# A change to a kernel

A Trainium2 kernel in raw Bass. Each change is traced through the code before it is run; then its result is given, and at the end why.

## The inputs

From the reference program:

~~~python
kernel_name = 'mk_prb_d1_jaxref_r4_88d2cc'
~~~

The reference program's inputs, by name, type and shape:

~~~text
L0_attn_x: float32 [16, 512, 256]
L0_attn_Wq: float32 [256, 256]
L0_attn_Wk: float32 [256, 256]
L0_attn_Wv: float32 [256, 256]
L0_attn_Wo: float32 [256, 256]
L0_attn_qn_w: float32 [16]
L0_attn_kn_w: float32 [16]
L0_ffn_centroids: float32 [8, 256]
L0_ffn_ln_g: float32 [256]
L0_ffn_ln_b: float32 [256]
L0_ffn_w1: float32 [8, 256, 1024]
L0_ffn_b1: float32 [8, 1024]
L0_ffn_w2: float32 [8, 1024, 256]
L0_ffn_b2: float32 [8, 256]
~~~

## The kernel

This version passes the check below. Parts that the changes do not touch are left out, as marked.

~~~python
import numpy as np
import concourse.bass as bass
from concourse import mybir
from contextlib import ExitStack
F32 = mybir.dt.float32
F32R = mybir.dt.float32r
BF16 = mybir.dt.bfloat16
I32 = mybir.dt.int32
U32 = mybir.dt.uint32
ALU = mybir.AluOpType
ACT = mybir.ActivationFunctionType
AX = mybir.AxisListType
B, N, D = 16, 512, 256
H, DH = 16, 16
E, F = 8, 1024
T = B * N
C = T // E
P = 128
NT = T // P
# ... lines 20 to 23 left out
RMS_EPS = float(np.finfo(np.float32).eps)
LOWEST = float(np.finfo(np.float32).min)
SCALE = DH ** -0.5
SAFE_BOUND = 60.0
BITS = 3
CAND = 2 ** BITS - 1
LOW_BITS = 14
HIGH_STEPS = (32 - LOW_BITS) // BITS
LOW_STEPS = -(-LOW_BITS // BITS)
STEPS = HIGH_STEPS + LOW_STEPS
UNIT = 2.0 ** (LOW_BITS + 1)
START = -2.0 ** (31 - LOW_BITS) * UNIT
TAKEN = -2.0 ** 21 * UNIT
STEP = [UNIT * 2.0 ** (BITS * i) for i in reversed(range(HIGH_STEPS))] + [2.0 ** (BITS * i) for i in reversed(range(LOW_STEPS))]
# ... lines 38 to 46 left out
ROUNDS = STEPS + 1
COLS = NT // PERIODS
HOT = 4
ORDER = ROUTE + (E - 1) * ROUNDS + 2
# ... lines 51 to 83 left out
def routed(at):
    ex, i = divmod(at - ROUTE, ROUNDS)
    return (ex, i) if 0 <= ex < E else (None, None)
# ... lines 87 to 97 left out
    return {ORDER: (0, 1), ORDER + 1: (2, 3, 4), ORDER + 2: (5, 6, 7)}.get(at, ())
def attention_and_routing(nc, a, out, k, ctx):
    x_batch = a["x"].rearrange("b (c p) d -> b p c d", p=P)
    out_batch = out.rearrange("(b c p) d -> b p c d", c=CH, p=P)
    parts_dram = nc.dram_tensor("parts", (2, 2, 2, P, N), F32, kind="Internal").ap()
    shift_dram = nc.dram_tensor("shifts", (2, 32, P), F32, kind="Internal").ap()
    def sb(name, shape, dt=F32):
        return ctx.enter_context(nc.sbuf_tensor(name, shape, dt))
    def sb2(name, shape, dt, later):
        with nc.sbuf_tensor(name, shape, dt) as first:
            pass
        return first, sb(f"{name}_{later[0]}", shape, later[1])
    def ps(name, shape):
        return ctx.enter_context(nc.psum_tensor(name, shape, F32))
    def sem(name):
        return ctx.enter_context(nc.semaphore(name))
    ctx.enter_context(nc.allow_low_precision(reason="integers of at most P are exact in bfloat16"))
    w_act = {n: [sb2(f"w{n}{i}", [P, KD, D], F32R, ("act", F32)) for i in range(2)] for n in "qk"}
    w = {n: [sb(f"w{n}{i}", [P, KD, D], F32R) for i in range(2)] for n in "vo"}
    for n in "qk":
        w[n] = [first for first, _ in w_act[n]]
    qk_row = sb("qk_row", [P, 2, DH])
    wq_row = sb("wq_row", [P, DH])
    qk_col = sb("qk_col", [P, 2])
    wq_col = sb("wq_col", [P, 1])
    flag_f = sb("flag_f", [1, 1])
    flag = sb("flag", [1, 1], I32)
    eps_rms = sb("eps_rms", [P, 1])
    cent = sb("cent", [P, KD, E])
    centg = sb("centg", [P, KD, 32])
    oc = sb("oc", [P, E])
    xb = [sb(f"xb{i}", [P, CH, D]) for i in range(XB)]
    st = [sb(f"st{i}", [P, CH, 6]) for i in range(2)]
    mv = [sb(f"mv{i}", [P, CH, 2]) for i in range(2)]
    veps = [sb(f"veps{i}", [P, CH]) for i in range(2)]
    rstd = [sb(f"rstd{i}", [P, CH]) for i in range(2)]
    var2 = [sb(f"var2{i}", [P, CH]) for i in range(2)]
    rstd2 = [sb(f"rstd2{i}", [P, CH]) for i in range(2)]
    xT_w1 = [sb2(f"xT{2 + i}", [P, KD, N], F32, ("w1", F32R)) for i in range(4)]
    xT = [sb(f"xT{i}", [P, KD, N]) for i in range(XRING) if not 2 <= i < 6]
    xT[2:2] = [first for first, _ in xT_w1]
    sT = sb("sT", [P, CH, 32])
    sm = sb("sm", [P, CH, E])
    xh = [sb(f"xh{i}", [P, KD, N], F32R) for i in range(2)]
    xl = [sb(f"xl{i}", [P, KD, N], F32R) for i in range(2)]
    raw_nT = [sb2(f"raw{u}", [P, 2, N], F32, ("nT", F32R)) for u in range(2)]
    raw = [first for first, _ in raw_nT]
    sq = sb("sq", [P, 2, N])
    ssq = sb("ssq", [P, 64])
    lg = sb("lg", [P, 64])
    rs = [sb(f"rs{u}", [P, 64]) for u in range(2)]
    full = sb("full", [P, 2, N])
    hi = sb("hi", [P, 2, N], F32R)
    lo = sb("lo", [P, 2, N], F32R)
    stack = {n: [sb(f"st{n}{u}", [P, 4, N], F32R) for u in range(2)] for n in "qk"}
    v1, v1_hid = sb2("v1", [P, CH, H, VW], F32, ("hid", F32R))
    v = [sb("v0", [P, CH, H, VW]), v1]
    prob_hid = [sb2(f"prob{2 + i}", [P, 2, N], F32, ("hid", F32R)) for i in range(4)]
    prob = [sb(f"prob{i}", [P, 2, N]) for i in range(2)] + [first for first, _ in prob_hid]
    oT_hid = [sb2(f"oT{i}", [P, 16, 32], F32, ("hid", F32R)) for i in range(2)]
    oT = [first for first, _ in oT_hid]
    rden = [sb(f"rden{i}", [P, 16]) for i in range(2)]
    otok = sb("otok", [P, 16, 32])
    onf = sb("onf", [P, N])
    onh = sb("onh", [P, 2, N], F32R)
    onl = sb("onl", [P, 2, N], F32R)
    ao = [sb(f"ao{i}", [P, 2, D]) for i in range(2)]
    mx = sb("mx", [P, 4, 2, CH])
    sh = [sb(f"sh{i}", [32, P], F32R) for i in range(2)]
    shf = sb("shf", [32, P])
    scores = sb("scores", [P, E, NT])
    tokens = sb("tokens", [P, NT])
    ones_h = sb("ones_h", [P, P], BF16)
# ... lines 171 to 177 stand in the diff
    gt = sb("gt", [P, NT], BF16)
    gt_cnt = sb("gt_cnt", [P, 1], BF16)
    eq = sb("eq", [P, NT], BF16)
# ... lines 181 to 192 stand in the diff
    slot_p = sb("slot_p", [P, NT], BF16)
    slot_t = sb("slot_t", [P, NT], BF16)
    iota = sb("iota", [P, P])
    iota_h = sb("iota_h", [P, NT], BF16)
    S = [ps(f"S{i}", [P, 2, N]) for i in range(2)]
    pv = ps("pv", [P, N])
    W = [ps(f"W{i}", [P, N]) for i in range(2)]
    R = ps("R", [P, N])
    c_w = {n: sem(f"c_load_{n}") for n in "qkvo"}
    c_const, c_hi, c_lo, c_wq, c_flag, c_gain, c_offb, c_oc, c_ocs, c_dve, c_pool, c_below, c_pv = (
        sem(f"c_{n}") for n in ("const", "hi", "lo", "wq", "flag", "gain", "offb", "oc", "ocs", "dve", "pool", "below", "pv"))
    c_xh = [sem(f"c_xh{m}") for m in range(2)]
    c_x0, c_ssq, c_lg, c_rs, c_col, c_stack = (sem(f"c_{n}") for n in ("x0", "ssq", "lg", "rs", "col", "stack"))
    s_x = [sem(f"s_x{i}") for i in range(XB)]
    s_bn, s_mv, s_ve, s_rstd, s_v2, s_rstd2, s_xn, s_turn, s_xT, s_sc, s_sT, s_sm, s_score, s_xh, s_xl = (
        sem(f"s_{n}") for n in ("bn", "mv", "ve", "rstd", "v2", "rstd2", "xn", "turn", "xT", "sc", "sT", "sm", "score", "xh", "xl"))
    s_proj, s_raw, s_sq, s_ssq, s_lg, s_rs, s_rk, s_rsq, s_rq, s_full, s_hi, s_lo = (
        sem(f"s_{n}") for n in ("proj", "raw", "sq", "ssq", "lg", "rs", "rk", "rsq", "rq", "full", "hi", "lo"))
    s_part = {(n, part): sem(f"s_part_{n}_{part}") for n in "qk" for part in ("hi", "lo")}
    s_stack = [sem(f"s_stack{u}") for u in range(2)]
    s_vp, s_v, s_qk, s_exp, s_pv, s_oT, s_rden, s_otok, s_on, s_onh, s_onl, s_wo, s_ao = (
        sem(f"s_{n}") for n in ("vp", "v", "qk", "exp", "pv", "oT", "rden", "otok", "on", "onh", "onl", "wo", "ao"))
# ... lines 215 to 223 stand in the diff
                     for i in range(HOT)] for j in range(2))
    hot_p, hot_t = ([h.rearrange("p (t q s) -> p t q s", t=COLS // 2, s=2) for h in hs] for hs in (hot_p, hot_t))
    hot_e = [xb[0][:, i, :].bitcast(BF16).rearrange("p (t q s) -> p t q s", t=COLS // 2, s=2) for i in range(2)]
# ... lines 227 to 233 stand in the diff
            e.wait_ge(s_turn, 2 * (m - XB) + 2)
        e.dma_start(xb[m % XB][:, :, :], x_batch[m]).then_inc(s_x[m % XB], 16)
    def load_first_x(e, half):
        at = slice(2 * half, 2 * half + 2)
        e.dma_start(xb[0][:, at, :], x_batch[0][:, at, :]).then_inc((s_x[0], c_x0)[half], 16)
    def put_part(e, nb, u, n, part):
        i = "qk".index(n)
        done = 2 * (2 * nb + u) + (1 if n == "k" else 2)
        e.wait_ge(s_hi if part == "hi" else s_lo, done)
        if nb and part == "hi" and n == "k":
            e.wait_ge(s_stack[u], 96 * nb)
        e.dma_start(parts_dram[u, i, ("hi", "lo").index(part)],
                    (hi if part == "hi" else lo)[:, i, :].bitcast(F32)).then_inc(s_part[n, part], 16)
    def put_parts(e, nb, u):
        for n in "kq":
            put_part(e, nb, u, n, "hi")
            put_part(e, nb, u, n, "lo")
    def stack_rows(e, u, n, part, r, pairs=slice(0, 4), done=None):
        src = parts_dram[u, "qk".index(n), part].rearrange("(p e) n -> e p n", e=2 * DH)
        e.dma_start(stack[n][u][r:P:4, pairs, :].bitcast(F32), src[:, pairs, :]).then_inc(done or s_stack[u], 16)
    def get_stack(e, nb, u):
        if nb:
            e.wait_ge(s_qk, HS * (nb - 1) + 16 * u + 16)
        half = 16 * (2 * nb + u + 1)
        e.wait_ge(s_part["k", "hi"], half)
        stack_rows(e, u, "k", 0, 0)
        stack_rows(e, u, "k", 0, 2)
        e.wait_ge(s_part["k", "lo"], half)
        stack_rows(e, u, "k", 1, 1)
        e.wait_ge(s_part["q", "hi"], half)
        stack_rows(e, u, "q", 0, 0)
        stack_rows(e, u, "q", 0, 1)
        e.wait_ge(s_part["q", "lo"], half)
        stack_rows(e, u, "q", 1, 2)
    def first_stack(e):
        now, then = slice(0, 2), slice(2, 4)
        put_part(e, 0, 0, "k", "hi")
        put_part(e, 0, 0, "k", "lo")
        e.wait_ge(c_pool, 1)
        e.wait_ge(s_part["k", "hi"], 16)
        stack_rows(e, 0, "k", 0, 0, now, c_stack)
        stack_rows(e, 0, "k", 0, 2, now, c_stack)
        e.wait_ge(s_part["k", "lo"], 16)
        stack_rows(e, 0, "k", 1, 1, now, c_stack)
        e.wait_ge(c_dve, 1)
        e.wait_ge(s_part["q", "hi"], 16)
        stack_rows(e, 0, "q", 0, 0, now, c_stack)
        stack_rows(e, 0, "q", 0, 1, now, c_stack)
        e.wait_ge(s_part["q", "lo"], 16)
        stack_rows(e, 0, "q", 1, 2, now, c_stack)
        stack_rows(e, 0, "k", 0, 0, then)
        stack_rows(e, 0, "k", 0, 2, then)
        stack_rows(e, 0, "k", 1, 1, then)
        stack_rows(e, 0, "q", 0, 0, then)
        stack_rows(e, 0, "q", 0, 1, then)
        stack_rows(e, 0, "q", 1, 2, then)
    def shift_sync(e, n, u):
        at = [(i, h, 64 * h + 4 * i + 3) for i in range(2) for h in range(2)]
        src = [shift_dram[i].rearrange("(p e c) q -> e p (c q)", e=2, c=CH) for i in range(2)]
        e.dma_start(shift_dram.rearrange("i r (a b) -> (i r a) b", b=NT), zero[:, :]).then_inc(g_zero, 16)
        e.wait_ge(g_zero, 80 * n + 16)
        for i, h, row in at:
            e.dma_start(stack["q"][u][row:row + 1, :, :].bitcast(F32), src[i][h:h + 1]).then_inc(g_zero, 16)
        e.wait_ge(g_zero, 80 * (n + 1))
        e.wait_ge(g_shl, n + 1)
        for i in range(2):
            e.dma_start(shift_dram[i], sh[i][:, :].bitcast(F32)).then_inc(g_out, 16)
        e.wait_ge(g_out, 32 * (n + 1))
        for i, h, row in at:
            e.dma_start(stack["q"][u][row:row + 1, :, :].bitcast(F32), src[i][h:h + 1]).then_inc(g_in, 16)
        e.wait_ge(g_in, 64 * (n + 1))
    def sync_program(e, x):
        load_first_x(e, 0)
        for dst, src in ((k["ident"][:, :], a["ident"]), (cent[:, :, :], a["centroids"]),
                         (k["gain"][:, :], a["ln_g"]), (k["offset"][:, :], a["ln_b"]), (qk_row[:, :, :], a["qk_row"]),
                         (qk_col[:, :], a["qk_col"]),
                         (tokens[:, :], a["tokens"]), (cand[:, :, :], a["cand"]), (iota[:, :], a["iota"])):
# ... lines 311 to 332 left out
    def turn_x(e, m, d):
# ... lines 334 to 338 left out
        to = S[m][:, d, :] if m < 2 else R[:, :]
# ... lines 340 to 342 left out
    def score_x(e, m):
# ... lines 344 to 348 left out
        for d in range(KD):
            for j in range(4):
                ins = e.matmul(R[32 * j:32 * j + 32, 0:P], centg[:, d, :],
# ... lines 352 to 434 left out
    def route_tensor(e, ex, i):
        if i == 0 and ex:
            if ex < E - 1:
                e.wait_ge(r_pc, STEPS * ex + 1)
            else:
                e.wait_ge(r_last, 1)
            e.matmul(R[:, NT:2 * NT], below[:, :], sel[:, :], start=True, stop=True)
            e.matmul(R[:, 2 * NT:3 * NT], ones_h[:, :], sel[:, :], start=True, stop=True).then_inc(r_rank, 1)
        if ex == E - 1:
            e.matmul(R[:, 3 * NT:4 * NT], below[:, :], sel_last[:, :], start=True, stop=True)
            e.matmul(R[:, 4 * NT:5 * NT], ones_h[:, :], sel_last[:, :], start=True, stop=True).then_inc(r_rank, 1)
        elif i < STEPS:
            e.wait_ge(r_pc, STEPS * ex + i + 1)
            e.matmul(R[:, 0:CAND], ones_h[:, :], part_cnt[:, :], start=True, stop=True).then_inc(r_cnt, 1)
        else:
            e.wait_ge(r_ch, 3 * ex + 3)
            e.matmul(R[:, 0:1], ones_h[:, :], gt_cnt[:, :], start=True, stop=True)
            e.matmul(R[:, NT:2 * NT], below[:, :], eq[:, :], start=True, stop=True)
            e.matmul(R[:, 2 * NT:3 * NT], ones_h[:, :], eq[:, :], start=True, stop=True).then_inc(r_tie, 1)
    def order_tensor(e, i):
        e.wait_ge(r_hot, i + 1)
        for t in range(COLS):
            ins = e.matmul(R[:, 0:2 * NT], hot_p[i % HOT][:, t // 2, :, t % 2], hot_t[i % HOT][:, t // 2, :, t % 2],
                           start=(i == 0 and t == 0), stop=(i == PERIODS - 1 and t == COLS - 1))
        ins.then_inc(r_order, 1)
    def tensor_program(e, x):
# ... lines 461 to 476 left out
        for d in range(KD):
            ins = e.matmul(pv[:, 0:E], offb[:, d, :], cent[:, d, :], start=(d == 0), stop=(d == KD - 1))
# ... lines 479 to 489 left out
        for b in range(B):
            nb = b + 1
            for kk in range(PERIODS):
# ... lines 493 to 512 left out
                if scored(at - 3) is not None:
# ... lines 514 to 531 left out
                if scored(at - 1) is not None:
                    turn_x(e, scored(at - 1), 0)
                if scored(at - 2) is not None:
                    turn_x(e, scored(at - 2), 1)
                ex, i = routed(at)
                if ex is not None and (ex < E - 1 or i == 0):
# ... lines 538 to 549 left out
    def evict_xT(e, m, d):
# ... lines 551 to 553 left out
        e.activation(xT[m % XRING][:, d, :], R[:, :], ACT.Copy).then_inc(s_xT, 1)
# ... lines 555 to 565 left out
    def first_inverse_rms(e, n):
        at = slice(32 * n, 32 * n + 32)
        summed, logs, done = (c_ssq, c_lg, c_rs) if n else (s_ssq, s_lg, s_rs)
        e.wait_ge(summed, 1)
        e.activation(lg[:, at], ssq[:, at], ACT.Ln, bias=eps_rms[:, 0:1], scale=1.0 / DH).then_inc(logs, 1)
# ... lines 571 to 576 left out
    def inverse_rms(e, nb, u):
# ... lines 578 to 581 left out
        e.activation(lg[:, :], ssq[:, :], ACT.Ln, bias=eps_rms[:, 0:1], scale=1.0 / DH).then_inc(s_lg, 1)
# ... lines 583 to 599 left out
    def scalar_program(e, x):
# ... lines 601 to 623 left out
        for b in range(B):
            nb = b + 1
            for kk in range(PERIODS):
                at = PERIODS * b + kk
                if scored(at - 2) is not None:
                    evict_xT(e, scored(at - 2), 0)
                if scored(at - 3) is not None:
# ... lines 631 to 650 left out
    def moments(e, m):
# ... lines 652 to 666 left out
        e.tensor_scalar(veps[m % 2][:, :], mv[m % 2][:, :, 1], LN_EPS, None, ALU.add).then_inc(s_ve, 1)
    def norm_x(e, m):
        e.wait_ge(s_rstd, m + 1)
        for c in range(CH):
            ins = e.tensor_scalar(xb[m % XB][:, c, :], xb[m % XB][:, c, :], mv[m % 2][:, c, 0:1], rstd[m % 2][:, c:c + 1],
                                  ALU.subtract, ALU.mult)
        ins.then_inc(s_xn, 1)
    def second_variance(e, m):
# ... lines 675 to 677 left out
        e.tensor_tensor(var2[i][:, :], rstd[i][:, :], rstd[i][:, :], ALU.mult).then_inc(s_v2, 1)
        e.wait_ge(s_v2, n + 1)
        e.tensor_tensor(var2[i][:, :], var2[i][:, :], mv[i][:, :, 1], ALU.mult).then_inc(s_v2, 1)
        e.wait_ge(s_v2, n + 2)
        e.tensor_scalar(var2[i][:, :], var2[i][:, :], LN_EPS, None, ALU.add).then_inc(s_v2, 1)
# ... lines 683 to 689 left out
    def first_sums(e, n):
        e.wait_ge(s_sq, 2 - n)
        e.tensor_reduce(ssq[:, 32 * n:32 * n + 32], sq[:, n, :].rearrange("p (r d) -> p r d", d=DH), AX.X,
                        ALU.add).then_inc(c_ssq if n else s_ssq, 1)
    def first_rest(e, n):
        e.wait_ge(s_hi, 2 - n)
        e.scalar_tensor_tensor(lo[:, n, :], full[:, n, :], 1.0 if n else wq_col[:, 0:1], hi[:, n, :].bitcast(F32),
                               ALU.mult, ALU.subtract).then_inc(s_lo, 1)
    def keep_score(e, m):
        e.wait_ge(s_sc, m + 1)
        if m:
            e.wait_ge(s_sm, m)
        e.transpose(sT[:, :, :].rearrange("p c e -> p (c e)"), R[:, 0:P]).then_inc(s_sT, 1)
        e.wait_ge(s_sT, m + 1)
        e.wait_ge(s_rstd2, m + 1)
        if m:
            e.wait_ge(s_score, m)
        e.tensor_tensor(sm[:, :, :], sT[:, :, 0:E], rstd2[m % 2][:, :].unsqueeze(2).broadcast_to([P, CH, E]),
                        ALU.mult).then_inc(s_sm, 1)
        e.wait_ge(s_sm, m + 1)
        e.tensor_tensor(scores[:, :, CH * m:CH * (m + 1)].rearrange("p e c -> p c e"), sm[:, :, :],
                        oc[:, :].unsqueeze(1).broadcast_to([P, CH, E]), ALU.add).then_inc(s_score, 1)
    def turn_raw(e, nb, i):
        u, n = i // 2, i % 2
        e.wait_ge(s_proj, 4 * nb + turn_of(nb, i) + 1)
        if nb:
            e.wait_ge(s_full, 2 * (2 * (nb - 1) + u) + 2)
        e.transpose(raw[u][:, n, :], W[n][:, :]).then_inc(s_raw, 1)
    def sum_squares(e, nb, u):
        n = 2 * nb + u
        e.wait_ge(s_sq, 2 * n + 2)
        if n:
            e.wait_ge(s_lg, n)
        e.tensor_reduce(ssq[:, :], sq[:, :, :].rearrange("p n (r d) -> p (n r) d", d=DH), AX.X, ALU.add).then_inc(s_ssq, 1)
    def turn_back(e, nb, u, n):
        done = 2 * nb + u
        if n == "k":
            e.wait_ge(s_rk, done + 1)
        else:
            e.wait_ge(s_rq, done + 1)
        if done:
            e.wait_ge(s_lo, 2 * (done - 1) + (1 if n == "k" else 2))
        i = "qk".index(n)
        e.transpose(full[:, i, :], raw[u][:, i, :]).then_inc(s_full, 1)
    def copy_v(e, nb, i):
        e.wait_ge(s_vp, 2 * nb + turn_of(nb, i) + 1)
        if nb >= 2:
            e.wait_ge(s_pv, 16 * (nb - 1))
        e.tensor_copy(v[nb % 2][:, 2 * i:2 * i + 2, :, 0:DH],
                      W[i][:, :].rearrange("p (c h d) -> p c h d", c=2, h=H)).then_inc(s_v, 1)
    def denominators(e, b, q):
        n = 4 * b + q
        e.wait_ge(s_pv, 4 * n + 4)
        if n >= 2:
            e.wait_ge(s_otok, n - 1)
        e.transpose(oT[n % 2][:, :, :].rearrange("p r w -> p (r w)"), pv[:, :]).then_inc(s_oT, 1)
        e.wait_ge(s_oT, n + 1)
        e.reciprocal(rden[n % 2][:, :], oT[n % 2][:, :, DH]).then_inc(s_rden, 1)
    def turn_o(e, b, u):
        n = 2 * b + u
        e.wait_ge(s_otok, 2 * n + 2)
        if n:
            e.wait_ge(s_onl, n)
        e.transpose(onf[:, :], otok[:, :, :].rearrange("p r w -> p (r w)")).then_inc(s_on, 1)
    def shift_vector(e, n):
        for i in range(16):
            p, c = i // 4, i % 4
            e.wait_ge(g_mm, 16 * n + i + 1)
            e.tensor_reduce(mx[:, p, :, c], S[i % 2][:, :, :], AX.X, ALU.max).then_inc(g_red, 1)
        e.wait_ge(g_red, 16 * n + 16)
        e.tensor_scalar(mx[:, :, :, :], mx[:, :, :, :], -1.0, None, ALU.mult).then_inc(g_neg, 1)
        e.wait_ge(g_turn, n + 1)
        e.tensor_copy(shf[:, :], S[0][0:32, 0, 0:P]).then_inc(g_shf, 1)
        e.wait_ge(g_shf, n + 1)
        e.tensor_copy(sh[0][:, :], shf[:, :]).then_inc(g_shh, 1)
        e.wait_ge(g_shh, n + 1)
        e.tensor_tensor(sh[1][:, :], shf[:, :], sh[0][:, :].bitcast(F32), ALU.subtract).then_inc(g_shl, 1)
    def split_scores(e, ex):
# ... lines 768 to 773 stand in the diff
        e.wait_ge(r_split, 6 * ex + 1)
        e.tensor_tensor(bits, bits, words, ALU.bitwise_xor).then_inc(r_split, 1)
        e.wait_ge(r_split, 6 * ex + 2)
        e.tensor_scalar(parts, bits, LOW_BITS, None, ALU.arith_shift_right).then_inc(r_split, 1)
        e.wait_ge(r_split, 6 * ex + 3)
        e.tensor_scalar(scores[:, ex, :], parts, UNIT, None, ALU.mult).then_inc(r_split, 1)
        e.tensor_scalar(bits, bits, 2 ** LOW_BITS - 1, None, ALU.bitwise_and).then_inc(r_split, 1)
        e.wait_ge(r_split, 6 * ex + 5)
        e.tensor_copy(low[:, ex, :], bits).then_inc(r_split, 1)
    def ask(e, ex, i):
        n = STEPS * ex + i
        if i == 0:
# ... lines 786 to 792 stand in the diff
            e.wait_ge(r_best, n)
            e.scalar_tensor_tensor(low_key, high_key, best[:, 0:1], low[:, ex, :], ALU.subtract, ALU.add).then_inc(r_key, 1)
            e.wait_ge(r_key, 4 * ex + 3)
            e.memset(best[:, :], 0.0).then_inc(r_key, 1)
            e.wait_ge(r_key, 4 * ex + 4)
        else:
            e.wait_ge(r_best, n)
        key = high_key if i < HIGH_STEPS else low_key
        e.scalar_tensor_tensor(ge[:, :, :], key.unsqueeze(1).broadcast_to([P, CAND, NT]), best[:, 0:1],
                               cand[:, i, :].unsqueeze(2).broadcast_to([P, CAND, NT]), ALU.subtract, ALU.is_ge).then_inc(r_ge, 1)
        e.wait_ge(r_ge, n + 1)
        e.tensor_reduce(part_cnt[:, :], ge[:, :, :], AX.X, ALU.add).then_inc(r_pc, 1)
# ... lines 805 to 813 stand in the diff
        e.tensor_scalar(gt[:, :], low_key, best[:, 0:1], None, ALU.is_gt).then_inc(r_ch, 1)
        e.tensor_scalar(eq[:, :], low_key, best[:, 0:1], None, ALU.is_equal).then_inc(r_ch, 1)
        e.wait_ge(r_ch, n + 1)
        e.tensor_reduce(gt_cnt[:, :], gt[:, :], AX.X, ALU.add).then_inc(r_ch, 1)
    def choose_ties(e, ex):
        e.wait_ge(r_tie, ex + 1)
# ... lines 820 to 858 stand in the diff
        e.wait_ge(r_last, 6)
        e.tensor_copy(slot_t[:, :], slot_div[:, :]).then_inc(r_last, 1)
        e.wait_ge(r_last, 7)
        e.tensor_copy(slot_p[:, :], slot_i[:, :]).then_inc(r_last, 1)
    def order_columns(e, i):
        def pair(t, n):
            return t[:, COLS * i:COLS * (i + 1)].rearrange("p (t s) -> p t s", s=2).unsqueeze(2).broadcast_to([P, COLS // 2, n, 2])
        def rows(n):
            return iota_r[:, 0:n, :].unsqueeze(1).broadcast_to([P, COLS // 2, n, 2])
        if i == 0:
            e.wait_ge(r_last, 9)
            e.wait_ge(r_iota, 2)
        if i >= HOT:
            e.wait_ge(r_order, i - HOT + 1)
        if i >= 2:
            e.wait_ge(r_hot, i - 1)
        e.tensor_tensor(hot_e[i % 2], rows(NT), pair(slot_t, NT), ALU.is_equal).then_inc(r_eq, 1)
        e.tensor_tensor(hot_p[i % HOT], rows(P), pair(slot_p, P), ALU.is_equal)
        e.wait_ge(r_eq, i + 1)
        e.tensor_scalar(hot_t[i % HOT][:, :, 0:NT, :], hot_e[i % 2], tokens[:, 0:1], None, ALU.mult)
        e.tensor_tensor(hot_t[i % HOT][:, :, NT:2 * NT, :], hot_e[i % 2], pair(iota_h, NT), ALU.mult).then_inc(r_hot, 1)
    def keep_order(e):
        e.wait_ge(r_order, PERIODS)
        e.tensor_copy(slot[:, :], R[:, 0:NT]).then_inc(r_last, 1)
        e.wait_ge(r_last, 10)
        e.scalar_tensor_tensor(k["order_rows"][:, :], R[:, NT:2 * NT], float(P), slot[:, :], ALU.mult, ALU.add).then_inc(r_kept, 1)
    def vector_program(e, x):
        for u in range(2):
# ... lines 887 to 893 stand in the diff
        split_weights(e, "k")
        split_weights(e, "q")
        norm_x(e, 0)
        e.wait_ge(c_const, 16 * CONSTS)
        e.scalar_tensor_tensor(wq_row[:, :], qk_row[:, 0, :], SCALE, qk_row[:, 1, :], ALU.mult, ALU.mult).then_inc(c_wq, 1)
        e.scalar_tensor_tensor(wq_col[:, :], qk_col[:, 0:1], SCALE, qk_col[:, 1:2], ALU.mult, ALU.mult).then_inc(c_col, 1)
        e.wait_ge(c_gain, 1)
        e.tensor_tensor(centg[:, :, 0:E], cent[:, :, :], k["gain"][:, :].unsqueeze(2).broadcast_to([P, KD, E]),
                        ALU.mult).then_inc(c_gain, 1)
        e.tensor_copy(offb, k["offset"][:, :].unsqueeze(2).broadcast_to([P, KD, P])).then_inc(c_offb, 1)
        e.wait_ge(c_wq, 1)
        e.tensor_reduce(flag_f[:, :], wq_row[0:1, :], AX.X, ALU.max, apply_absolute_value=True).then_inc(c_flag, 1)
        e.wait_ge(c_flag, 1)
        e.tensor_scalar(flag[:, :], flag_f[:, :], SAFE_BOUND / DH, None, ALU.is_gt).then_inc(c_flag, 1)
        split_first(e, 0)
        moments(e, 1)
        turn_raw(e, 0, 1)
        split_weights(e, "v")
        first_sums(e, 1)
        second_variance(e, 0)
        turn_raw(e, 0, 0)
        first_sums(e, 0)
        turn_back(e, 0, 0, "k")
        turn_raw(e, 0, 3)
        first_rest(e, 1)
        turn_raw(e, 0, 2)
        turn_back(e, 0, 0, "q")
        norm_x(e, 1)
        first_rest(e, 0)
        copy_v(e, 0, 1)
        copy_v(e, 0, 0)
        split_first(e, 1)
        e.wait_ge(c_oc, 1)
        e.tensor_copy(oc[:, :], pv[:, 0:E]).then_inc(c_ocs, 1)
        second_variance(e, 1)
        e.wait_ge(c_ocs, 1)
        keep_score(e, 0)
        sum_squares(e, 0, 1)
        turn_raw(e, 1, 0)
        split_weights(e, "o")
        keep_score(e, 1)
        e.wait_ge(c_flag, 2)
        needed = e.value_load(flag[0:1, 0:1], min_val=0, max_val=1)
        moments(e, 2)
        turn_back(e, 0, 1, "k")
        turn_back(e, 0, 1, "q")
        for b in range(B):
            nb = b + 1
            for kk in range(PERIODS):
                at = PERIODS * b + kk
                if kk % 4 == 0:
                    with e.If(needed > 0):
                        shift_vector(e, 2 * b + kk // 4)
                ex, i = routed(at)
                if at == ROUTE:
# ... lines 949 to 955 stand in the diff
                        answer(e, ex, i - 1)
                    if i < STEPS:
                        ask(e, ex, i)
                    else:
                        choose(e, ex)
                if ex == E - 1 and i == 0:
                    rest(e)
                if ex == E - 1 and i == 1:
                    place_rest(e)
                for m in (nb, nb + 1):
                    for i in range(4):
                        if m < B and qk_at(m, i) + 1 == at:
                            turn_raw(e, m, i)
                if scored(at) is not None and at:
                    moments(e, scored(at))
                if scored(at - 1) is not None:
                    norm_x(e, scored(at - 1))
                    second_variance(e, scored(at - 1))
                if scored(at - 3) is not None:
                    keep_score(e, scored(at - 3))
                for u in range(2):
                    if nb < B and squares_at(nb, u) == at:
                        sum_squares(e, nb, u)
                for i in range(2):
                    if nb < B and v_at(nb, i) + 1 == at:
                        copy_v(e, nb, i)
                if b and kk == 1:
                    turn_o(e, b - 1, 1)
                if kk == 5:
                    turn_o(e, b, 0)
                if b and kk == 0:
                    denominators(e, b - 1, 3)
                if kk in (2, 4, 6):
                    denominators(e, b, kk // 2 - 1)
                for u in range(2):
# ... lines 991 to 997 stand in the diff
                    e.tensor_copy(iota_r, iota[:, :].unsqueeze(2).broadcast_to([P, P, 2])).then_inc(r_iota, 1)
                for i in ordered(at):
                    order_columns(e, i)
                if at == ORDER + 3:
                    keep_order(e)
                if nb == B and kk in (2, 3):
                    x["first_w1"](e, 2 * kk - 4)
                    x["first_w1"](e, 2 * kk - 3)
                if nb == B and kk == 4:
                    x["first_moments"](e, 0)
                if nb == B and kk == 5:
                    x["first_scale"](e, 0)
                    x["first_moments"](e, 1)
                if nb == B and kk == 6:
                    for d in range(KD):
                        x["first_affine"](e, d)
                    for d in range(KD):
                        x["split_n"](e, 0, d)
                if nb == B and kk == 7:
                    x["first_scale"](e, 1)
        denominators(e, B - 1, 3)
        turn_o(e, B - 1, 1)
    def first_power(e, m):
        e.wait_ge(s_ve, m + 1)
        if m >= 2:
            e.wait_ge(s_v2, 3 * (m - 1))
        e.tensor_tensor(rstd[m % 2][:, :], veps[m % 2][:, :], k["half"][:, 0:CH], ALU.pow).then_inc(s_rstd, 1)
    def second_power(e, m):
        e.wait_ge(s_v2, 3 * m + 3)
        if m >= 2:
            e.wait_ge(s_sm, m - 1)
        e.tensor_tensor(rstd2[m % 2][:, :], var2[m % 2][:, :], k["half"][:, 0:CH], ALU.pow).then_inc(s_rstd2, 1)
    def split_x(e, nb):
        src, i = xT[nb % XRING], nb % 2
        e.wait_ge(s_xT, 2 * nb + 2)
        if nb >= 2:
            e.wait_ge(s_vp, 2 * (nb - 1))
        e.tensor_copy(xh[i][:, :, :], src[:, :, :]).then_inc(s_xh, 1)
        e.wait_ge(s_xh, nb - 1)
        for d in range(KD):
            e.tensor_tensor(xl[i][:, d, :], src[:, d, :], xh[i][:, d, :].bitcast(F32), ALU.subtract).then_inc(s_xl, 1)
    def square(e, nb, i):
        u, n = i // 2, i % 2
        e.wait_ge(s_raw, 4 * nb + turn_of(nb, i) + 1)
        if 2 * nb + u:
            e.wait_ge(s_ssq, 2 * nb + u)
        e.tensor_tensor(sq[:, n, :], raw[u][:, n, :], raw[u][:, n, :], ALU.mult).then_inc(s_sq, 1)
    def scale_qk(e, nb, u):
        n = 2 * nb + u
        q, kk = (raw[u][:, i, :].rearrange("p (r d) -> p r d", d=DH) for i in range(2))
        e.wait_ge(s_rs, n + 1)
        e.tensor_tensor(kk, kk, rs[u][:, 32:64].unsqueeze(2).broadcast_to([P, 32, DH]), ALU.mult).then_inc(s_rk, 1)
        e.tensor_tensor(q, q, rs[u][:, 0:32].unsqueeze(2).broadcast_to([P, 32, DH]), ALU.mult).then_inc(s_rsq, 1)
        e.wait_ge(s_rsq, n)
        e.tensor_tensor(q, q, wq_row[:, :].unsqueeze(1).broadcast_to([P, 32, DH]), ALU.mult).then_inc(s_rq, 1)
    def first_scale_qk(e):
        q, kk = (raw[0][:, i, :].rearrange("p (r d) -> p r d", d=DH) for i in range(2))
        e.wait_ge(c_rs, 1)
        e.tensor_tensor(kk, kk, rs[0][:, 32:64].unsqueeze(2).broadcast_to([P, 32, DH]), ALU.mult).then_inc(s_rk, 1)
        e.wait_ge(s_rs, 1)
        e.tensor_tensor(q, q, rs[0][:, 0:32].unsqueeze(2).broadcast_to([P, 32, DH]), ALU.mult).then_inc(s_rq, 1)
    def split_qk(e, nb, u):
        half = 2 * nb + u
        for i, n in ((1, "k"), (0, "q")):
            done = 2 * half + 2 - i
            e.wait_ge(s_full, done)
            if half:
                e.wait_ge(s_part[n, "hi"], 16 * half)
            e.tensor_copy(hi[:, i, :], full[:, i, :]).then_inc(s_hi, 1)
            e.wait_ge(s_hi, done)
            if half:
                e.wait_ge(s_part[n, "lo"], 16 * half)
            e.tensor_tensor(lo[:, i, :], full[:, i, :], hi[:, i, :].bitcast(F32), ALU.subtract).then_inc(s_lo, 1)
    def divide(e, b, q):
# ... lines 1072 to 1075 left out
        e.tensor_tensor(otok[:, :, DH * g:DH * (g + 1)], oT[n % 2][:, :, 0:DH],
                        rden[n % 2][:, :].unsqueeze(2).broadcast_to([P, 16, DH]), ALU.mult).then_inc(s_otok, 1)
# ... lines 1078 to 1085 left out
    def gpsimd_program(e, x):
# ... lines 1087 to 1097 left out
        e.affine_select(out=below[:, :], in_=below[:, :], compare_op=ALU.is_ge, fill=0.0,
# ... lines 1099 to 1109 left out
        for b in range(B):
            nb = b + 1
            for kk in range(PERIODS):
                at = PERIODS * b + kk
                if scored(at) is not None and at:
                    first_power(e, scored(at))
                if scored(at - 1) is not None:
# ... lines 1117 to 1150 left out
    tiles = dict(xT=xT, xb=xb, xh=xh, xl=xl, stack=stack, prob=prob, sq=sq, full=full, hi=hi, lo=lo,
# ... lines 1152 to 1154 left out
                 scores=scores, onh=onh, onl=onl, flat=flat, S=S, pv=pv, W=W, R=R,
                 s_xl=s_xl, s_sc=s_sc, s_vp=s_vp, s_ssq=s_ssq, s_lo=s_lo, s_part=s_part, s_exp=s_exp, s_oT=s_oT, s_wo=s_wo,
                 s_pv=s_pv, s_ao=s_ao, s_out=s_out, s_raw=s_raw, s_full=s_full, s_rsq=s_rsq, r_key=r_key, r_order=r_order,
                 r_kept=r_kept)
    return tiles, dict(sync=sync_program, tensor=tensor_program, scalar=scalar_program, vector=vector_program,
                       gpsimd=gpsimd_program)
def experts(nc, a, out, k, ctx, t):
    U = 2
    UNITS = E * U
# ... lines 1164 to 1166 left out
    def sb(name, shape, dt=F32):
        return ctx.enter_context(nc.sbuf_tensor(name, shape, dt))
# ... lines 1169 to 1175 left out
    b1 = sb("b1", [P, E, NFC])
    b2 = [flat(t["scores"])[:, D * i:D * (i + 1)] for i in range(2)]
    order = k["order_rows"]
# ... lines 1179 to 1202 left out
    def turned(n, d):
        return (t["R"], t["pv"] if n else t["W"][0])[d]
# ... lines 1205 to 1220 left out
    def load_w2(e, ex):
        if ex:
            e.wait_ge(f_w2l, SPLITS * ex)
        else:
            e.wait_ge(t["r_order"], PERIODS)
        for i in range(2):
            e.dma_start(w2raw[i].rearrange("p (c d) -> p c d", d=D), a["w2"][ex][:, 4 * i:4 * i + 4, :]).then_inc(f_w2, 16)
    def load_b2(e, ex):
        if ex == 0:
            e.wait_ge(t["r_key"], 4 * (E - 1))
# ... lines 1231 to 1236 left out
    def sync_program(e):
        load_w2(e, 0)
        for ex in range(E):
            load_b2(e, ex)
            if ex + 1 < E:
                load_w1(e, ex + 1)
                load_w2(e, ex + 1)
        for u in range(2):
            e.wait_ge(t["s_out"][u], 16 * B)
            e.wait_ge(f_out[u], 16 * CH * E)
    def turn(e, n, d):
# ... lines 1248 to 1252 left out
        if n == 0:
            if d == 0:
                e.wait_ge(t["r_kept"], 1)
# ... lines 1256 to 1390 left out
    def first_scale(e, n):
# ... lines 1392 to 1394 left out
        for c in range(CH):
            ins = e.tensor_scalar(z[:, c, :], g[n][:, c, :], mv[n][:, c, 0:1], inv[n][:, 1, c:c + 1], ALU.subtract, ALU.mult)
# ... lines 1397 to 1399 left out
    def first_affine(e, d):
# ... lines 1401 to 1403 left out
        e.tensor_scalar(nf[:, d, :], turned(0, d)[:, :], k["gain"][:, d:d + 1], k["offset"][:, d:d + 1],
                        ALU.mult, ALU.add).then_inc(f_nf, 1)
# ... lines 1406 to 1411 left out
    def scale_vector(e, n):
# ... lines 1413 to 1416 left out
        for c in range(2, CH):
            ins = e.tensor_scalar(z[:, c, :], g[u][:, c, :], mv[u][:, c, 0:1], inv[u][:, 1, c:c + 1], ALU.subtract, ALU.mult)
        ins.then_inc(f_zv, 1)
    def add_x(e, n):
        u, ex = n % G, n // U
# ... lines 1422 to 1425 left out
        for c in range(CH):
            e.scalar_tensor_tensor(g[u][:, c, :], g[u][:, c, :], xscale[u][:, c:c + 1], b2[ex % 2],
                                   ALU.mult, ALU.add).then_inc(f_base, 1)
# ... lines 1429 to 1452 left out
    def finish(e, n, c):
# ... lines 1454 to 1458 left out
        e.scalar_tensor_tensor(y[u][:, c, :], down[c % 2][:, 0:D], xshift[n % G][:, c:c + 1], g[n % G][:, c, :],
                               ALU.add, ALU.add).then_inc(f_y, 1)
# ... lines 1461 to 1497 left out
    def gather(e, n, c):
# ... lines 1499 to 1501 left out
        elif n == 0:
            e.wait_ge(t["r_kept"], 1)
        e.indirect_dma_start(out=g[u][:, c, :], out_offset=None, in_=a["x"].rearrange("b n d -> (b n) d"),
                             in_offset=bass.IndirectOffsetOnAxis(ap=order[:, CH * n + c:CH * n + c + 1], axis=0)
                             ).then_inc(f_g[u], 16)
    def scatter(e, n, c):
# ... lines 1508 to 1512 left out
        e.indirect_dma_start(out=out, out_offset=bass.IndirectOffsetOnAxis(ap=order[:, CH * n + c:CH * n + c + 1], axis=0),
                             in_=y[u][:, c, :], in_offset=None, compute_op=ALU.add).then_inc(f_out[u], 16)
    def scales(e, n):
# ... lines 1516 to 1525 left out
        e.tensor_tensor(va[u][:, 0, :], mv[u][:, :, 1], k["eps_ln"][:, :], ALU.add).then_inc(f_std, 1)
        e.wait_ge(f_std, i + 1)
        e.tensor_tensor(va[u][:, 1, :], va[u][:, 0, :], k["eps_ln"][:, :], ALU.mult).then_inc(f_std, 1)
        e.wait_ge(f_std, i + 2)
        e.tensor_tensor(va[u][:, 1, :], va[u][:, 1, :], mv[u][:, :, 1], ALU.add).then_inc(f_std, 1)
# ... lines 1531 to 1533 left out
        e.tensor_tensor(nm[u][:, :], mv[u][:, :, 0], minus[:, :], ALU.mult).then_inc(f_std, 1)
        e.wait_ge(f_std, i + 5)
        e.tensor_tensor(zshift[u][:, :], nm[u][:, :], inv[u][:, 1, :], ALU.mult).then_inc(f_std, 1)
        e.tensor_tensor(xscale[u][:, :], inv[u][:, 0, :], one[:, :], ALU.add)
        e.tensor_tensor(xshift[u][:, :], nm[u][:, :], inv[u][:, 0, :], ALU.mult).then_inc(f_std, 1)
# ... lines 1539 to 1552 left out
def kernel(**inputs):
# ... lines 1554 to 1558 left out
    cand = np.array([[(c + 1) * s for c in range(CAND)] for s in STEP], np.float32)
    arrays = {
# ... lines 1561 to 1568 left out
        "w1": i["L0_ffn_w1"].reshape(E, KD, P, F).transpose(0, 2, 1, 3),
        "w2": i["L0_ffn_w2"].reshape(E, NFC, P, D).transpose(0, 2, 1, 3),
        "b1": i["L0_ffn_b1"].reshape(E, NFC, P).transpose(2, 0, 1),
# ... lines 1572 to 1574 left out
        "iota": np.broadcast_to(np.arange(P, dtype=np.float32)[None], (P, P)),
        "cand": np.broadcast_to(cand[None], (P, STEPS, CAND)),
# ... lines 1577 to 1587 left out
~~~

## The check

Each version is built for the chip and then run in the instruction-level simulator with its race detector on. The run must end, and the outputs must be finite and agree with the reference within bounds. A version can fail by a data race, a semaphore race, a deadlock, NaN or inf, wrong values, a read of memory that it has not written, or a refusal by the build. The simulator fills memory that was never written with NaN and refuses most reads of bytes that still belong to an earlier tile.

## Change 1, to the kernel above

~~~diff
--- before.py
+++ after.py
@@ -171,7 +171,6 @@
     below = sb("below", [P, P], BF16)
     cand = sb("cand", [P, STEPS, CAND])
     best = sb("best", [P, 1])
-    digit = sb("digit", [P, 1])
     ge = sb("ge", [P, CAND, NT], BF16)
     part_cnt = sb("part_cnt", [P, CAND], BF16)
     gem = sb("gem", [P, CAND])
@@ -181,12 +180,8 @@
     need = sb("need", [P, 1])
     zero = sb("zero", [P, NT])
     csum = sb("csum", [P, 1 + NT])
-    rank = sb("rank", [P, NT])
-    tie = sb("tie", [P, NT])
     sel = sb("sel", [P, NT], BF16)
-    taken = sb("taken", [P, NT])
     sel_last = sb("sel_last", [P, NT], BF16)
-    rank_last = sb("rank_last", [P, NT])
     slot = sb("slot", [P, NT])
     slot_i = sb("slot_i", [P, NT], I32)
     slot_div = sb("slot_div", [P, NT], I32)
@@ -215,9 +210,9 @@
     s_out = [sem(f"s_out{i}") for i in range(2)]
     g_mm, g_red, g_neg, g_turn, g_shf, g_shh, g_shl, g_out, g_in, g_zero = (
         sem(f"g_{n}") for n in ("mm", "red", "neg", "turn", "shf", "shh", "shl", "out", "in", "zero"))
-    r_split, r_key, r_ge, r_pc, r_cnt, r_dg, r_best, r_ch, r_tie, r_sel, r_rank, r_place, r_last, r_iota, r_eq, r_hot, r_order, r_kept = (
+    r_split, r_key, r_ge, r_pc, r_cnt, r_dg, r_best, r_ch, r_tie, r_sel, r_rank, r_place, r_last, r_iota, r_eq, r_hot, r_order, r_kept, r_taken = (
         sem(f"r_{n}") for n in ("split", "key", "ge", "pc", "cnt", "dg", "best", "ch", "tie", "sel", "rank", "place", "last",
-                                "iota", "eq", "hot", "order", "kept"))
+                                "iota", "eq", "hot", "order", "kept", "taken"))
     land = {n: xT[6 + i][:, 0, :].rearrange("p (d f) -> p d f", d=KD) for i, n in enumerate("qkvo")}
     offb = onf[:, 0:KD * P].rearrange("p (d f) -> p d f", d=KD)
     hot_p, hot_t = ([xT[8 + i // 2][:, i % 2, :].bitcast(BF16) if j == 0 else xT[6 + i // 2][:, i % 2, :].bitcast(BF16)
@@ -227,7 +222,9 @@
     iota_r = xb[0][:, 2, 0:P].bitcast(BF16).rearrange("p (q s) -> p q s", s=2)
     word, part = (xb[2][:, 2, NT * i:NT * (i + 1)].bitcast(I32) for i in range(2))
     low = xb[2][:, 0:2, :].rearrange("p c d -> p (c d)").rearrange("p (e t) -> p e t", e=E)
-    high_key, low_key = R[:, 5 * NT:6 * NT], R[:, 6 * NT:7 * NT]
+    high_key, low_key, taken = (R[:, j * NT:(j + 1) * NT] for j in (5, 6, 7))
+    tie, rank = high_key, low_key
+    digit = R[:, NT - 1:NT]
     CONSTS = 9
     def load_x(e, m):
         if m >= XB:
@@ -768,6 +765,7 @@
         bits, words, parts = word, scores[:, ex, :].bitcast(I32), part
         if ex == 0:
             e.wait_ge(s_score, B)
+            e.memset(taken, 0.0).then_inc(r_taken, 1)
         else:
             e.wait_ge(r_split, 6 * ex)
         e.tensor_scalar(bits, words, 31, 1, ALU.arith_shift_right, ALU.logical_shift_right).then_inc(r_split, 1)
@@ -786,7 +784,9 @@
             e.wait_ge(r_split, 6 * ex + 6)
             if ex:
                 e.wait_ge(r_sel, 2 * ex)
-            e.scalar_tensor_tensor(high_key, taken[:, :], TAKEN, scores[:, ex, :], ALU.mult, ALU.add).then_inc(r_key, 1)
+            else:
+                e.wait_ge(r_taken, 1)
+            e.scalar_tensor_tensor(high_key, taken, TAKEN, scores[:, ex, :], ALU.mult, ALU.add).then_inc(r_key, 1)
             e.memset(best[:, :], START).then_inc(r_key, 1)
             e.wait_ge(r_key, 4 * ex + 2)
         elif i == HIGH_STEPS:
@@ -805,9 +805,9 @@
     def answer(e, ex, i):
         n = STEPS * ex + i
         e.wait_ge(r_cnt, n + 1)
-        e.tensor_scalar(gem[:, :], R[:, 0:CAND], float(C), None, ALU.is_ge, ALU.add, accum_out=digit[:, :]).then_inc(r_dg, 1)
+        e.tensor_scalar(gem[:, :], R[:, 0:CAND], float(C), None, ALU.is_ge, ALU.add, accum_out=digit).then_inc(r_dg, 1)
         e.wait_ge(r_dg, n + 1)
-        e.scalar_tensor_tensor(best[:, :], digit[:, :], STEP[i], best[:, :], ALU.mult, ALU.add).then_inc(r_best, 1)
+        e.scalar_tensor_tensor(best[:, :], digit, STEP[i], best[:, :], ALU.mult, ALU.add).then_inc(r_best, 1)
     def choose(e, ex):
         n = 3 * ex
         e.wait_ge(r_best, STEPS * (ex + 1))
@@ -820,39 +820,39 @@
         e.tensor_scalar(need[:, :], R[:, 0:1], -1.0, float(C), ALU.mult, ALU.add).then_inc(r_place, 1)
         e.tensor_tensor_scan(csum[:, 1:1 + NT], R[:, 2 * NT:3 * NT], zero[:, :], 0.0, ALU.add, ALU.add).then_inc(r_place, 1)
         e.wait_ge(r_place, 8 * ex + 2)
-        e.tensor_tensor(rank[:, :], R[:, NT:2 * NT], csum[:, 0:NT], ALU.add).then_inc(r_place, 1)
+        e.tensor_tensor(rank, R[:, NT:2 * NT], csum[:, 0:NT], ALU.add).then_inc(r_place, 1)
         e.wait_ge(r_place, 8 * ex + 3)
-        e.scalar_tensor_tensor(tie[:, :], rank[:, :], need[:, 0:1], eq[:, :], ALU.is_lt, ALU.mult).then_inc(r_place, 1)
+        e.scalar_tensor_tensor(tie, rank, need[:, 0:1], eq[:, :], ALU.is_lt, ALU.mult).then_inc(r_place, 1)
         e.wait_ge(r_place, 8 * ex + 4)
-        e.tensor_tensor(sel[:, :], gt[:, :], tie[:, :], ALU.add).then_inc(r_sel, 1)
+        e.tensor_tensor(sel[:, :], gt[:, :], tie, ALU.add).then_inc(r_sel, 1)
         e.wait_ge(r_sel, 2 * ex + 1)
-        e.tensor_tensor(taken[:, :], taken[:, :], sel[:, :], ALU.add).then_inc(r_sel, 1)
+        e.tensor_tensor(taken, taken, sel[:, :], ALU.add).then_inc(r_sel, 1)
     def place(e, ex):
         n = 8 * ex + 4
         if ex + 1 < E - 1:
-            e.wait_ge(r_cnt, STEPS * (ex + 1) + 1)
+            e.wait_ge(r_cnt, STEPS * (ex + 1) + 3)
         else:
             e.wait_ge(r_rank, E)
         e.tensor_tensor_scan(csum[:, 1:1 + NT], R[:, 2 * NT:3 * NT], zero[:, :], 0.0, ALU.add, ALU.add).then_inc(r_place, 1)
         e.wait_ge(r_place, n + 1)
-        e.tensor_tensor(rank[:, :], R[:, NT:2 * NT], csum[:, 0:NT], ALU.add).then_inc(r_place, 1)
+        e.tensor_tensor(rank, R[:, NT:2 * NT], csum[:, 0:NT], ALU.add).then_inc(r_place, 1)
         e.wait_ge(r_place, n + 2)
-        e.scalar_tensor_tensor(rank[:, :], rank[:, :], float(C * ex), sel[:, :], ALU.add, ALU.mult).then_inc(r_place, 1)
+        e.scalar_tensor_tensor(rank, rank, float(C * ex), sel[:, :], ALU.add, ALU.mult).then_inc(r_place, 1)
         e.wait_ge(r_place, n + 3)
-        e.tensor_tensor(slot[:, :], slot[:, :], rank[:, :], ALU.add).then_inc(r_place, 1)
+        e.tensor_tensor(slot[:, :], slot[:, :], rank, ALU.add).then_inc(r_place, 1)
     def rest(e):
         e.wait_ge(r_sel, 2 * (E - 1))
-        e.tensor_scalar(sel_last[:, :], taken[:, :], -1.0, 1.0, ALU.mult, ALU.add).then_inc(r_last, 1)
+        e.tensor_scalar(sel_last[:, :], taken, -1.0, 1.0, ALU.mult, ALU.add).then_inc(r_last, 1)
     def place_rest(e):
         e.wait_ge(r_rank, E)
         e.wait_ge(r_place, 8 * (E - 1))
         e.tensor_tensor_scan(csum[:, 1:1 + NT], R[:, 4 * NT:5 * NT], zero[:, :], 0.0, ALU.add, ALU.add).then_inc(r_last, 1)
         e.wait_ge(r_last, 2)
-        e.tensor_tensor(rank_last[:, :], R[:, 3 * NT:4 * NT], csum[:, 0:NT], ALU.add).then_inc(r_last, 1)
+        e.tensor_tensor(rank, R[:, 3 * NT:4 * NT], csum[:, 0:NT], ALU.add).then_inc(r_last, 1)
         e.wait_ge(r_last, 3)
-        e.scalar_tensor_tensor(rank_last[:, :], rank_last[:, :], float(C * (E - 1)), sel_last[:, :], ALU.add, ALU.mult).then_inc(r_last, 1)
+        e.scalar_tensor_tensor(rank, rank, float(C * (E - 1)), sel_last[:, :], ALU.add, ALU.mult).then_inc(r_last, 1)
         e.wait_ge(r_last, 4)
-        e.tensor_tensor(slot_i[:, :], slot[:, :], rank_last[:, :], ALU.add).then_inc(r_last, 1)
+        e.tensor_tensor(slot_i[:, :], slot[:, :], rank, ALU.add).then_inc(r_last, 1)
         e.wait_ge(r_last, 5)
         e.tensor_scalar(slot_div[:, :], slot_i[:, :], P.bit_length() - 1, None, ALU.logical_shift_right).then_inc(r_last, 1)
         e.tensor_scalar(slot_i[:, :], slot_i[:, :], P - 1, None, ALU.bitwise_and).then_inc(r_last, 1)
@@ -887,7 +887,7 @@
             ins = e.memset(stack["q"][u][:, :, :].bitcast(F32), 0.0)
         ins.then_inc(c_dve, 1)
         e.memset(pv[:, :], 0.0).then_inc(c_pv, 1)
-        for t, val in ((eps_rms, RMS_EPS), (slot, 0.0), (taken, 0.0), (csum, 0.0), (zero, 0.0), (ones_h, 1.0)):
+        for t, val in ((eps_rms, RMS_EPS), (slot, 0.0), (csum, 0.0), (zero, 0.0), (ones_h, 1.0)):
             e.memset(t[:, :], val)
         e.memset(centg[:, :, :], 0.0).then_inc(c_gain, 1)
         moments(e, 0)
@@ -949,7 +949,7 @@
                     split_scores(e, 0)
                 if ex is not None and i == 0 and ex:
                     choose_ties(e, ex - 1)
-                if ex is not None and i == 1 and ex:
+                if ex is not None and ex and i == (3 if ex < E - 1 else 1):
                     place(e, ex - 1)
                 if ex is not None and ex < E - 1:
                     if i:
@@ -991,7 +991,7 @@
                     if nb < B and back_at(nb, u) == at:
                         turn_back(e, nb, u, "k")
                         turn_back(e, nb, u, "q")
-                if routed(at)[1] == 6 and routed(at)[0] < E - 2:
+                if routed(at)[1] == 4 and routed(at)[0] < E - 2:
                     split_scores(e, routed(at)[0] + 1)
                 if at == ORDER - PERIODS:
                     e.tensor_copy(iota_h[:, :], iota[:, 0:NT]).then_inc(r_iota, 1)
~~~

### Trace

1. The diff, in order.
 - The SBUF tiles `digit`, `rank`, `tie`, `taken` and `rank_last` are removed.
 - One semaphore, `r_taken`, is added.
 - Views of PSUM tile `R` are added: `taken` at block 7, `tie = high_key` (block 5), `rank = low_key` (block 6), and `digit` at column NT-1.
 - `split_scores(0)` clears `taken`; `ask(0, 0)` waits for that.
 - `answer`, `choose_ties`, `place`, `rest` and `place_rest` use the views.
 - `place` waits for `r_cnt` +3 instead of +1.
 - The start-up memset of `taken` goes.
 - `place` moves from round 1 to round 3 (round 1 stays for the last expert).
 - `split_scores(ex + 1)` moves from round 6 to round 4.

2. Numbers. T = 8192, NT = 64, C = 1024. CAND = 7, HIGH_STEPS = 18 // 3 = 6, LOW_STEPS = 5, STEPS = 11, ROUNDS = 12. `R` is [128, 512] fp32, one bank. Counts use columns 0..6, tie and selection ranks 64..191, last ranks 192..319. `high_key` is 320..383, `low_key` 384..447, `taken` 448..511, `digit` column 63. No routing matmul names column 63 or anything from 320 up. SBUF shrinks.

3. Does any Vector instruction now take two PSUM tensors? The Trainium skill's PSUM page says the second would read as zeros.
 - `high_key` from `taken` and `scores`: one.
 - `rank` from `R[:, NT:2 * NT]` and `csum`: one.
 - `tie` from `rank` and `eq`; `sel` from `gt` and `tie`; `taken` from itself and `sel`: one each.
 - `place` pairs `rank` with `sel` and `slot` with `rank`; `place_rest` pairs `rank` with `sel_last`, then `slot`: one each.
 - `best` takes `digit` with SBUF `best`: one.
 
 All writes into PSUM are fp32, a 4-byte dtype as that page requires, including `accum_out=digit`. Everything starts at partition 0, and all of these run on VectorE.

4. Who writes `taken` before its first read? `split_scores` at ex 0 issues `e.memset(taken, 0.0).then_inc(r_taken, 1)`, and `ask(0, 0)` does `e.wait_ge(r_taken, 1)` before reading. The memset follows `e.wait_ge(s_score, B)`. `turn_x` writes the full width of `R`, so a late turn would destroy it. The sixteenth `s_score` depends on the sixteenth score matmuls, which consume the turned and evicted `xT[15 % XRING]`, so turns and evictions are over. The experts' turn into `R` waits for `r_kept`. It holds.

5. Do matmuls with `start=True` in the same bank damage `taken`, `rank` or `digit`? The PSUM page says first-matmul clearing touches bits, not data, and VectorE writes ignore the bits. `high_key` must survive such matmuls too. None of the new views seeds an accumulation. The only multi-matmul group in `R` from `ROUTE` on, `order_tensor`, covers columns 0..127, including column 63, after `digit` is dead, and its first matmul overwrites.

6. Can TensorE write the bank during the new VectorE accesses? Middle trip, ex = 2.
 - At (2, 0), `choose_ties(1)` waits `r_tie >= 2`. The next PE instruction, the `sel` rank, waits `r_pc >= 23`, set at the end of `ask(2, 0)`, after tie, rank, taken and the new high key.
 - PE then does the two rank matmuls and count 0, raising `r_cnt` to 23. VectorE's next `R` access is `answer(2, 0)`, which waits 23.
 - After `digit` is written, PE's next count waits for `r_pc` 24, behind it.
 - At (2, 3), `place(1)` waits `r_cnt >= 22 + 3 = 25`, the count of round 2, issued by PE at (2, 2) after `ask(2, 2)` made `r_pc` 25. The next PE matmul needs `r_pc` 26, from `ask(2, 3)` behind `place`.
 
 With the old threshold of 23, counts 1 and 2 would be partly uncovered; 25 covers all. No cycle arises, since each VectorE wait on PE is for an earlier round.

7. Is `rank` free where `place` writes it? Round 3 precedes round 6, where `low_key` is formed, and follows `choose_ties` of round 0. Live data then: `high_key` in block 5, `taken` in block 7, `sel` in SBUF. The scan and rank inputs in columns 64..191 came from the round 0 matmuls; rounds 0 to 2 wrote only 0..6. `low_key` at round 6 overwrites `rank` after `slot` read it: same in-order engine, with a wait on the later `r_best` between. Closed.

8. Does `tie` collide with `high_key`? `choose_ties` writes it after the previous expert's last low-key reads; the final high-key read was at round 6. `ask(ex, 0)` waits `r_sel >= 2 * ex`, after `sel` consumed `tie` and `taken` was updated. `rank` there replaces `low_key`, whose last readers `gt` and `eq` precede the `r_ch` on which PE bases `r_tie`. Closed.

9. Counts. `choose_ties(ex)` brings `r_place` to 8ex + 4 and `place(ex)` to 8ex + 8, before `choose_ties(ex + 1)` nine rounds later. The waits 8ex + 2 and n + 1 stay exact. For ex = 6, `place` runs at (7, 1).

10. Last trip. At (7, 0) `choose_ties(6)` runs, then `rest` waits `r_sel >= 14`, reads `taken` and sets `r_last` 1; PE holds on that. PE gives `r_rank` 7, then 8. At (7, 1) `place(6)` waits for 8, PE's last matmul before ordering, and raises `r_place` to 56, which `place_rest` awaits. It reuses `rank` after `slot` read it. `order_tensor` waits for `r_hot`, behind `r_last` 9, so these accesses are over.

11. The earlier split at round 4. `split_scores(ex + 1)` needs `r_split` at 6(ex + 1), reached by the previous split. It changes `scores[:, ex + 1]` and `low[:, ex + 1]`, which expert ex does not read, and no `R`. The `word` and `part` buffers were already in use from `ROUTE`. `load_b2(0)` waits for `r_key` 28, reached at (6, 6), after split 6 at (5, 4) and the read at (6, 0).

12. Weighing. The riskiest new access is `place` writing into `R` amid the counts; `e.wait_ge(r_cnt, STEPS * (ex + 1) + 3)` closes it, with PE's next `r_pc` wait. Lines between 352 and 434 are left out, so another use of `R` cannot be excluded there, but nothing printed suggests one. The forecast is a pass.

Verdict before the run: it passes the check (chance of passing: 90 in 100).

### Result

The version passed the check.

## Why change 1 passed

A near version failed with a data race:

~~~text
PsumBankConflict: PSUM bank conflict (core 0): DVE READ(R) and the earlier PE WRITE(R) both use PSUM bank 7, partitions 0-31, and nothing orders them: the earlier instruction is PE instruction #1483 and engine DVE is only synchronized with PE instructions through #1472.
Prior Instruction I-4153 :  PE Matmult wait:S[r_pc]>=14 out=[dt.float32@R_set:[[512, 128], [1, 7]]] in=[dt.bfloat16@part_cnt_set:[[7, 128], [1, 7]], dt.bfloat16@ones_h_set:[[128, 128], [1, 128]]] start_tensor_calc=True stop_tensor_calc=True tile_size=(128, 128) tile_position=(0, 0)  update:S[r_cnt]++1
[cut]
~~~

From that version to this one:

~~~diff
--- before.py
+++ after.py
@@ -831,5 +831,5 @@
         n = 8 * ex + 4
         if ex + 1 < E - 1:
-            e.wait_ge(r_cnt, STEPS * (ex + 1) + 1)
+            e.wait_ge(r_cnt, STEPS * (ex + 1) + 3)
         else:
             e.wait_ge(r_rank, E)
~~~

The most fragile point is moving `place(e, ex - 1)` from round 1 to round 3. It reads `R[:, 2 * NT:3 * NT]`, in the same bank where TensorE writes `R[:, 0:CAND]` each round. At (1, 3) `place(0)` runs after `ask(1, 2)`, which raised `r_pc` to 14 and released the round 2 count, but before `answer(e, ex, i - 1)`.

The wait `e.wait_ge(r_cnt, STEPS * (ex + 1) + 3)` is 11 + 3 = 14, exactly that count's increment. The next count needs `r_pc` 15, raised by `ask(1, 3)` behind `place`.

The near version waited for only 12. `answer(1, 1)` had already waited for 13, so only the round 2 count stayed uncovered. The message names that matmul: `wait:S[r_pc]>=14`, output `[1, 7]`. The DVE read is likely the scan opening `place(0)`.

In the kernel before the change, +1 sufficed because `place` stood in round 1, after count 0 only.

The deciding rule is in the message and the Trainium skill's PSUM page: two engines on one bank and quadrant must be ordered even at disjoint columns. That page gives an error and wrong reads on the chip; not run there.

The trace in hindsight. The forecast was right. Step 6 decided it, by matching 25 = 22 + 3 to the round 2 count and `r_pc` 26 to the next one. One statement there is false: "counts 1 and 2 would be partly uncovered". `answer(2, 1)` at (2, 2) waits for `r_cnt` 24, so count 1 is covered and only count 2 is not. Step 2's "No routing matmul names column 63" holds for `route_tensor` only; `order_tensor` writes `R[:, 0:2 * NT]`, as step 5 says.

Step 4, on turns and evictions being over, rested partly on left-out lines of `turn_x` and `score_x`. The pass settles for the simulator, on the paths that the run took, the doubt in step 12 about unseen uses of `R`.

To carry over. When a read of a PSUM tile moves to a later round, recount its wait against the last matmul already released into that bank, since disjoint columns give no protection between engines.
